# A change to a kernel

A Trainium2 kernel in Tile. Each change is traced through the code before it is run; then its result is given, and at the end why.

## The reference

~~~python
import numpy as np
import jax
import jax.numpy as jnp
def _softmax(x, axis=-1):
    return jax.nn.softmax(x, axis=axis)
def _gelu(x):
    return jax.nn.gelu(x, approximate=True)
def _silu(x):
    return jax.nn.silu(x)
def _sigmoid(x):
    return jax.nn.sigmoid(x)
def _layernorm(x, axis=-1, eps=1e-05):
    m = jnp.mean(x, axis=axis, keepdims=True)
    v = jnp.var(x, axis=axis, keepdims=True)
    return (x - m) / jnp.sqrt(v + eps)
def _scatter_add(tgt, idx, src, axis=0):
    return tgt.at[idx].add(src)
def _segment_sum(src, seg, n):
    return jax.ops.segment_sum(src, seg, n)
kernel_name = 'mk_gnn_resnorm_d1_gnn_r8_b32963'
def setup_inputs(seed: int=0):
    np.random.seed(seed)
    _w = jnp.asarray
    def _rec_inputs():
        import jax
        import jax.numpy as jnp
        _gk = jax.random.key(seed)
        x = -0.000202 + 1 * jax.random.normal(jax.random.fold_in(_gk, 1), (6250, 128), jnp.float32)
        src = jax.random.randint(jax.random.fold_in(_gk, 2), (100000,), 0, 6250, jnp.int32)
        dst = jax.random.randint(jax.random.fold_in(_gk, 3), (100000,), 0, 6250, jnp.int32)
        _o = jnp.argsort(dst, stable=True)
        src = src[_o]
        dst = dst[_o]
        edge_attr_4 = 0.000714719 + 1.00021 * jax.random.normal(jax.random.fold_in(_gk, 11), (100000, 4), jnp.float32)
        return (x, src, dst, edge_attr_4)
    x, src, dst, edge_attr_4 = _rec_inputs()
    def _L0_gnn_setup():
        import jax, jax.numpy as jnp
        import numpy as np
        N = 6250
        E = 100000
        H = 128
        ED = 4
        def layer_norm(x, g, b, eps=1e-05):
            mu = jnp.mean(x, axis=-1, keepdims=True)
            var = jnp.mean(jnp.square(x - mu), axis=-1, keepdims=True)
            return (x - mu) * jax.lax.rsqrt(var + eps) * g + b
        key = jax.random.key(seed)
        ks = jax.random.split(key, 12)
        def lin(k, fan_in, fan_out):
            bound = 1.0 / np.sqrt(fan_in)
            kw, kb = jax.random.split(k)
            W = jax.random.uniform(kw, (fan_in, fan_out), minval=-bound, maxval=bound, dtype=jnp.float32)
            b = jax.random.uniform(kb, (fan_out,), minval=-bound, maxval=bound, dtype=jnp.float32)
            return (W, b)
        node_features = jax.random.normal(ks[0], (N, H), dtype=jnp.float32)
        edge_index = jax.random.randint(ks[1], (2, E), 0, N, dtype=jnp.int32)
        edge_features = jax.random.normal(ks[2], (E, ED), dtype=jnp.float32)
        mW1, mb1 = lin(ks[3], 2 * H + ED, H)
        mW2, mb2 = lin(ks[4], H, H)
        uW1, ub1 = lin(ks[5], 2 * H, H)
        uW2, ub2 = lin(ks[6], H, H)
        ln_g = jnp.ones((H,), dtype=jnp.float32)
        ln_b = jnp.zeros((H,), dtype=jnp.float32)
        return {'node_features': node_features, 'edge_features': edge_features, 'mW1': mW1, 'mb1': mb1, 'mW2': mW2, 'mb2': mb2, 'uW1': uW1, 'ub1': ub1, 'uW2': uW2, 'ub2': ub2, 'ln_g': ln_g, 'ln_b': ln_b, 'edge_index': edge_index}
    _L0_gnn_all = _L0_gnn_setup()
    _L0_gnn_in = {k: v for k, v in _L0_gnn_all.items() if k in ('mW1', 'mb1', 'mW2', 'mb2', 'uW1', 'ub1', 'uW2', 'ub2', 'ln_g', 'ln_b')}
    del _L0_gnn_all
    return {'x': x, 'src': src, 'dst': dst, 'edge_attr_4': edge_attr_4, 'L0_gnn_mW1': _L0_gnn_in['mW1'], 'L0_gnn_mb1': _L0_gnn_in['mb1'], 'L0_gnn_mW2': _L0_gnn_in['mW2'], 'L0_gnn_mb2': _L0_gnn_in['mb2'], 'L0_gnn_uW1': _L0_gnn_in['uW1'], 'L0_gnn_ub1': _L0_gnn_in['ub1'], 'L0_gnn_uW2': _L0_gnn_in['uW2'], 'L0_gnn_ub2': _L0_gnn_in['ub2'], 'L0_gnn_ln_g': _L0_gnn_in['ln_g'], 'L0_gnn_ln_b': _L0_gnn_in['ln_b']}
def reference(x, src, dst, edge_attr_4, L0_gnn_mW1, L0_gnn_mb1, L0_gnn_mW2, L0_gnn_mb2, L0_gnn_uW1, L0_gnn_ub1, L0_gnn_uW2, L0_gnn_ub2, L0_gnn_ln_g, L0_gnn_ln_b):
    import jax
    import jax.numpy as jnp
    def _L0_gnn_ref(node_features, edge_features, mW1, mb1, mW2, mb2, uW1, ub1, uW2, ub2, ln_g, ln_b, edge_index):
        import jax, jax.numpy as jnp
        import numpy as np
        N = 6250
        E = 100000
        H = 128
        ED = 4
        def layer_norm(x, g, b, eps=1e-05):
            mu = jnp.mean(x, axis=-1, keepdims=True)
            var = jnp.mean(jnp.square(x - mu), axis=-1, keepdims=True)
            return (x - mu) * jax.lax.rsqrt(var + eps) * g + b
        src = edge_index[0]
        dst = edge_index[1]
        msg_in = jnp.concatenate([node_features[src], node_features[dst], edge_features], axis=1)
        h = jax.nn.silu(msg_in @ mW1 + mb1)
        messages = h @ mW2 + mb2
        aggregated = jax.ops.segment_sum(messages, dst, num_segments=N)
        upd_in = jnp.concatenate([node_features, aggregated], axis=1)
        u = jax.nn.silu(upd_in @ uW1 + ub1)
        updated = u @ uW2 + ub2
        return layer_norm(node_features + updated, ln_g, ln_b)
    edge_index = jnp.stack([src, dst])
    x = _layernorm(x + _L0_gnn_ref(x, edge_attr_4, L0_gnn_mW1, L0_gnn_mb1, L0_gnn_mW2, L0_gnn_mb2, L0_gnn_uW1, L0_gnn_ub1, L0_gnn_uW2, L0_gnn_ub2, L0_gnn_ln_g, L0_gnn_ln_b, edge_index), axis=-1)
    return x
~~~

## The kernel

This version passes the check below. Parts that the changes do not touch are left out, as marked.

~~~python
from contextlib import ExitStack
from bisect import bisect_right
from math import ceil, floor, prod, sqrt
import concourse.bass as bass
import concourse.tile as tile
from concourse import mybir
from concourse.masks import make_identity
from concourse._compat import with_exitstack
F32 = mybir.dt.float32
I32 = mybir.dt.int32
F16 = mybir.dt.float16
BF16 = mybir.dt.bfloat16
AF = mybir.ActivationFunctionType
OP = mybir.AluOpType
AX = mybir.AxisListType
ENG = mybir.EngineType
PSUM = bass.MemoryType.PSUM
DRAM = bass.MemoryType.DRAM
P = 128
EPS = 1e-5
IN_RANGE = "indices of nodes, which the reference takes to be in range"
@with_exitstack
def kernel_body(
    ctx: ExitStack,
    tc: tile.TileContext,
    x: bass.AP,
    src: bass.AP,
    dst: bass.AP,
    edge_attr: bass.AP,
    mW1: bass.AP,
    mb1: bass.AP,
    mW2: bass.AP,
    mb2: bass.AP,
    uW1: bass.AP,
    ub1: bass.AP,
    uW2: bass.AP,
    ub2: bass.AP,
    ln_g: bass.AP,
    ln_b: bass.AP,
    out: bass.AP,
):
    nc = tc.nc
    N, H = x.shape
    E, ED = edge_attr.shape
    assert H == P and mW1.shape[0] == 2 * H + ED
    NT = -(-N // P)
    NP = NT * P
    G = 8
    GE = G * P
    NG = -(-E // GE)
    assert NG <= P
    W = 80
    WS = 112
    NW = NP + W
    AW = 768
    K1 = W + ED
    RB = 14
# ... lines 58 to 64 stand in the diff
    NC = 10
    EC = E // NC
    EQ = 80
    EJ = EC // EQ
    TI = -(-E // P)
    SQ = 112
    SK = NG * G // SQ
    assert NG % RB == 0 and EC * NC == E and EJ * EQ == EC and SQ * SK == NG * G
    BN = 4
    batches = [(BN * k, BN) for k in range(NT // BN - 1)]
    rest_t = NT - BN * len(batches)
    batches += [(NT - rest_t, rest_t - 2), (NT - 2, 2)]
# ... lines 77 to 90 stand in the diff
        return listed.index(g)
    def stage_of(g):
        return next((j for j, l in enumerate(listed) if l >= g), len(listed))
    def x_stage(k):
        return stage_of(G * k - G - LEAD)
    def made_for(g):
        stage = stage_of(g - 4) - 1 if g in by_sort else turn_of(g) - LEAD
        return max(k for k in range(NB) if k < 2 or x_stage(k) + 2 < stage)
    def ahead(g, n):
        i = listed.index(g) + n
        return listed[i] if i < len(listed) else NG
    def window(b, half):
        def edge(node, sign):
            q = node * GE / N
            return q + sign * (sqrt(16 * max(q - q * q / GE, 0.0) + SLACK) + 1.5)
        lo = max(floor(edge(b * P, -1)), half * HB)
        hi = min(ceil(edge(min(b * P + P - 1, N - 1), 1)) + 1, half * HB + HB)
        return lo, hi
    consts = ctx.enter_context(tc.tile_pool(name="consts", bufs=1))
    dram = ctx.enter_context(tc.tile_pool(name="dram", bufs=1, space=DRAM))
    def groups(n, g):
        return [(i, min(g, n - i)) for i in range(0, n, g)]
    def tiles_of(g):
        return min(G, TI - g * G)
    def batch_of(g):
        return next(k for k in range(NB) if g <= last[k])
    def bcast(name, row):
        t = consts.tile([P, H], F32, name=name)
        nc.sync.dma_start(t, row.rearrange("(o f) -> o f", o=1).to_broadcast([P, H]))
        return t
    work_at, product_at = [0], [None]
    def counted(ins, to, share=1.0):
        work_at.append(work_at[-1] + share * max(P, prod(to.shape[1:])))
        product_at.append(ins)
    def matmul(to, *operands, share=1.0, **flags):
        counted(nc.tensor.matmul(to, *operands, **flags), to, share)
    def transpose(to, *operands):
        counted(nc.tensor.transpose(to, *operands), to)
    edges = ExitStack()
    edges.enter_context(tc.manual_schedule())
    kept = edges.enter_context(tc.tile_pool(name="kept", bufs=1))
    gath = edges.enter_context(tc.tile_pool(name="gath", bufs=AHEAD + 2))
    work = edges.enter_context(tc.tile_pool(name="edge", bufs=2))
    node = edges.enter_context(tc.tile_pool(name="node", bufs=2))
    ps = edges.enter_context(tc.tile_pool(name="edge_ps", bufs=2, space=PSUM))
    ps1 = edges.enter_context(tc.tile_pool(name="one_ps", bufs=1, space=PSUM))
    start = ExitStack()
    first = start.enter_context(tc.tile_pool(name="first", bufs=1, side="right"))
    def wide():
        return ps.tile([P, G, P], F32, name="pre")
    def narrow():
        return ps1.tile([P, 2 * P], F32, name="pt")
    def bank():
        return ps1.tile([P, BN, P], F32, name="pn")
    src_l = first.tile([SQ, SK, P], I32, name="src_l")
    nf_e = E // P
    nc.sync.dma_start(src_l[:, 0, :], src[: SQ * P].rearrange("(p c) -> p c", c=P))
    nf = N // P
    w1 = consts.tile([P, 2, H], F32, name="w1")
    xs, xT = {}, {}
    def load_x(eng, k, pool, **kw):
        i0, n = batches[k]
        xs[k] = pool.tile([P, BN, H], F32, **kw)
        if i0 + n > nf:
            nc.vector.memset(xs[k][:, nf - i0, :], 0.0)
            eng.dma_start(xs[k][: N - nf * P, nf - i0, :], x[nf * P :])
        n = min(n, nf - i0)
        eng.dma_start(
            xs[k][:, :n, :], x[i0 * P : (i0 + n) * P].rearrange("(i p) c -> p i c", p=P)
        )
    def load_first(k):
# ... lines 162 to 164 left out
        else:
            load_x(eng, k, first, name="xf", bufs=NX)
# ... lines 167 to 174 left out
    w_row_i = first.tile([P, W], I32, name="w_row_i")
    nc.gpsimd.iota(w_row_i, pattern=[[1, W]], base=0, channel_multiplier=0)
    p_row_i = first.tile([P, G], I32, name="p_row_i")
# ... lines 178 to 180 left out
    src_0 = first.tile([SQ, P], F32, name="src_0")
# ... lines 182 to 187 left out
    sd = dram.tile([4, QN * GE], F16, name="sd")
# ... lines 189 to 191 left out
    def fetch(g):
# ... lines 193 to 195 left out
        for i in range(tiles_of(g)):
            ins = nc.gpsimd.indirect_dma_start(
                out=rows[g][:, i, :],
                out_offset=None,
                in_=x if g < RAW else tab_a[:, :],
                in_offset=bass.IndirectOffsetOnAxis(ap=src_i[:, g, i : i + 1], axis=0),
            )
            if (g > RAW or g < RAW and G * g + i > 2) and i % 2 == 0:
                paced.append((ins, g, i))
    fetch(0)
    floor_i = first.tile([1, NG], I32, name="floor_i")
    ceil_i = first.tile([1, (NB + 1) * G], I32, name="ceil_i")
# ... lines 208 to 213 left out
    pos_i = first.tile([R, P], I32, name="pos_i")
    nc.gpsimd.iota(pos_i, pattern=[[P, P]], base=0, channel_multiplier=P * P)
    for g in range(1, RAW):
        fetch(g)
    b1 = bcast("b1", mb1)
    dst_l = first.tile([P, GE], I32, name="dst_l")
    full, rest = divmod(E, GE)
    low = full // 32 * 32
    if rest:
        nc.vector.memset(dst_l[low:NG], N)
    nc.sync.dma_start(dst_l[:low], dst[: low * GE].rearrange("(p j) -> p j", j=GE))
    for k in range(low, full):
# ... lines 226 to 234 left out
    A = kept.tile([P, NT, H], F32, name="A")
# ... lines 236 to 241 left out
    part_i = first.tile([P, 1], I32, name="part_i")
    nc.vector.tensor_scalar(part_i, p_row_i[:, 0:1], 2, None, op0=OP.logical_shift_right)
    part = consts.tile([P, 1], F32, name="part")
    nc.vector.tensor_scalar(part, part_i, -float(S0 // ED), None, op0=OP.add)
# ... lines 246 to 259 left out
        t, c = deg_at(g)
        return t[:, c : c + 1]
    rel = consts.tile([P, NG, G], F32, name="rel")
    base_p = consts.tile([P, NG], F32, name="base_p")
    base_i = consts.tile([1, NG], I32, name="base_i")
    off_i = consts.tile([1, NG], I32, name="off_i")
    bad_i = consts.tile([1, 1], I32, name="bad_i")
    rel_s = consts.tile([P, QN, G], F32, name="rel_s")
    apart = first.tile([R, 1], F32, name="apart")
    def to_row(col, n):
        pt = narrow()
        transpose(pt[0:1, :n], col, ident[:n, :n])
        return pt[0:1, :n]
    parts = {}
    def halves():
        return bank().rearrange("p i f -> p (i f)"), selected()
    def lists_1():
        base_c = first.tile([NG, 1], F32, name="base_c")
        nc.vector.tensor_copy(base_c, dst_l[:, 0:1])
        rel_n = first.tile([P, GE], F32, name="rel_n")[:NG]
        nc.vector.tensor_scalar(rel_n, dst_l, base_c, None, op0=OP.subtract)
        parts.update(base_c=base_c, rel_n=rel_n)
        nc.vector.memset(floor_i[:, 0:1], 0)
        nc.vector.memset(floor_i[:, last[NB - 2] + 1 :], batches[NB - 1][0] * P)
        nc.vector.memset(ceil_i[:, 84 + G // 2 :], batches[NB - 1][0] * P - W)
        nc.vector.memset(ceil_i[:, 92 + G // 2 :], NP)
        for g in range(NG):
            k = made_for(g)
            usual = (g + G // 2) // G
            if k < usual and g >= G:
                nc.vector.memset(
                    ceil_i[:, g + G // 2 : g + G // 2 + 1],
                    sum(n for _, n in batches[: k + 1]) * P - W,
                )
    def lists_2():
        n = G // 2
        to = rel.rearrange("c g i -> c i g")
        for h, pt in enumerate(halves()):
            for i in range(n):
                at = (h * n + i) * P
                transpose(
                    pt[:, i * NG : (i + 1) * NG], parts["rel_n"][:, at : at + P], ident[:NG, :NG]
                )
            nc.vector.tensor_copy(
                to[:, h * n : h * n + n, :], pt[:, : n * NG].rearrange("c (i g) -> c i g", g=NG)
            )
        base_f = first.tile([1, NG], F32, name="base_f")
        nc.vector.tensor_copy(base_f, to_row(parts["base_c"], NG))
        parts["base_f"] = base_f
    def lists_3():
        base_f = parts["base_f"]
        p_b = narrow()
        matmul(p_b[:, :NG], ones[0:1, :], base_f, start=True, stop=True)
        nc.vector.tensor_scalar(base_p, p_b[:, :NG], p_col, None, op0=OP.add)
        off = first.tile([1, NG], F32, name="off")
        nc.vector.tensor_copy(off, floor_i)
        nc.vector.tensor_sub(off, base_f, off)
        nc.vector.tensor_scalar(off_i, off, 0.0, float(AW - W), op0=OP.max, op1=OP.min)
        lim = first.tile([1, NG], F32, name="lim")
        nc.vector.tensor_copy(lim, ceil_i[:, G // 2 : G // 2 + NG])
        nc.vector.tensor_tensor(base_i, base_f, lim, op=OP.min)
        parts.update(off=off, lim=lim)
    def rest_of_sources():
        src_n = first.tile([SQ, SK, P], F32, name="src_n")
        nc.vector.tensor_copy(src_n[:, : SK - 1], src_l[:, 1:])
        k0 = 1
        for n, pt in zip((4, SK - 5), halves()):
            for k in range(n):
# ... lines 328 to 352 stand in the diff
    ea_l = {}
    def attributes(c):
        t = turn.tile([EQ, EJ * ED], F32, name="ea_l")
        chunk = edge_attr[c * EC : (c + 1) * EC]
        nc.sync.dma_start(t, chunk.rearrange("(q j) d -> q (j d)", q=EQ))
        ea_l[c] = t
    def attribute_rows(c):
        t = turn.tile([EQ, ED, EJ], F32, name="ea_t")
        nc.scalar.copy(t, ea_l.pop(c).rearrange("q (j d) -> q d j", d=ED))
        to = ea_d[:, c * EC : (c + 1) * EC]
        nc.scalar.dma_start(to.rearrange("d (q j) -> q d j", q=EQ), t)
    def destinations(g):
        near[g] = work.tile([P, GE], I32, name="near")[:W]
        n = min(GE, E - g * GE)
        if n < GE:
            nc.vector.memset(near[g][:, n:], N)
        nc.sync.dma_start(
            near[g][:, :n],
            dst[g * GE : g * GE + n].rearrange("(o e) -> o e", o=1).to_broadcast([W, n]),
        )
    def by_node(t):
        return t[:NP].rearrange("(i p) f -> p i f", p=P)
    def turned_x(k, pt, pool, **kw):
        n = batches[k][1]
        for i in range(n):
            transpose(pt[:, i, :], xs[k][:, i, :], ident)
        xT[k] = pool.tile([P, BN * P], F32, **kw)
        nc.scalar.copy(xT[k][:, : n * P], pt[:, :n, :].rearrange("p i f -> p (i f)"))
    def product(k, part, pm):
        n = batches[k][1]
        for i in range(n):
            matmul(
                pm[:, i, :], xT[k][:, i * P : (i + 1) * P], w1[:, part, :], start=True, stop=True
            )
    def make_b(k):
        i0, n = batches[k]
        pm = bank()
        product(k, 1, pm)
        tb = node.tile([P, BN, H], F32, name="o")
        nc.vector.tensor_add(tb[:, :n], pm[:, :n], b1[:, None, :].to_broadcast([P, n, H]))
        nc.sync.dma_start(by_node(tab_b)[:, i0 : i0 + n, :], tb[:, :n])
    def make_a(k, pm):
        i0, n = batches[k]
        product(k, 0, pm)
        nc.vector.tensor_copy(A[:, i0 : i0 + n], pm[:, :n])
        nc.sync.dma_start(by_node(tab_a)[:, i0 : i0 + n, :], A[:, i0 : i0 + n])
    def turned_first(k):
        pt = wide()
        if k < 2:
            turned_x(k, pt, node, name="xT", bufs=3)
        else:
            turned_x(k, pt, first, name="xT", bufs=2)
        return pt
    nc.vector.memset(src_l[:, SK - 1, :], 0)
    kf = (nf_e - SQ) // SQ
    nc.sync.dma_start(
        src_l[:, 1 : 1 + kf, :],
        src[SQ * P : (1 + kf) * SQ * P].rearrange("(k p c) -> p k c", p=SQ, c=P),
    )
    q0 = nf_e - (1 + kf) * SQ
    if q0:
        nc.sync.dma_start(
            src_l[:q0, SK - 1, :],
            src[(1 + kf) * SQ * P : nf_e * P].rearrange("(p c) -> p c", c=P),
        )
    if E % P:
        nc.sync.dma_start(
            src_l[q0 : q0 + 1, SK - 1, : E - nf_e * P],
# ... lines 421 to 428 left out
    def fill_ends():
        zeros = first.tile([W, H], F32, name="zeros")
        nc.vector.memset(zeros, 0.0)
        nc.sync.dma_start(tab_b[NP:NW], zeros)
        pad = first.tile([ED, NG * GE - E], F32, name="pad")
# ... lines 434 to 457 left out
    def merged():
        pt = narrow()
        transpose(pt[:, :H], w2, ident)
        w2t = first.tile([P, H], F32, name="w2t")
        nc.scalar.copy(w2t, pt[:, :H])
        pw = narrow()
        matmul(pw[:, :H], w2t, u1[:, 1, :], start=True, stop=True)
        nc.scalar.copy(wc, pw[:, :H])
        pb = narrow()
        matmul(pb[0:1, :H], mb2_col, u1[:, 1, :], start=True, stop=True)
        nc.scalar.copy(bc_row, pb[0:1, :H])
# ... lines 469 to 483 left out
    def load_bases(g):
        for to, of, eng, top in ((bases, base_i, ENG.SP, NP), (offs, off_i, ENG.DVE, AW - W)):
            _, vals = nc.values_load_multi_w_load_instructions(
# ... lines 487 to 494 left out
    def load(g):
# ... lines 496 to 500 left out
        nc.sync.dma_start(mv[turn_of(g) % NM][:W], tab_b[bass.ds(bases[g], W), :])
        nc.sync.dma_start(stbuf[turn_of(g) % NST][W:K1], ea_d[:, g * GE : (g + 1) * GE])
    oh, pre, xg, h_s = {}, {}, {}, {}
    def matrices(g):
# ... lines 505 to 507 left out
        nc.vector.tensor_scalar(
            stbuf[turn_of(g) % NST][:W],
# ... lines 510 to 513 left out
            op1=OP.add,
            accum_out=deg_col(g),
        )
        oh[g] = ohbuf[turn_of(g) % NST]
# ... lines 518 to 523 left out
    def turned_rows(g):
# ... lines 525 to 528 left out
        xg[g] = first.tile([P, G, P], F32, name="xg", bufs=2)
        nc.scalar.copy(xg[g], px)
    def before_rows(g):
        if g >= NG:
            return
        raw = g < RAW
        pre[g] = wide()
        st = stbuf[turn_of(g) % NST].rearrange("k (i c) -> k i c", i=G)
        for i in range(tiles_of(g)):
            matmul(
                pre[g][:, i, :], st[:, i, :], mv[turn_of(g) % NM], start=True, stop=not raw
# ... lines 540 to 545 left out
    def hidden(g):
# ... lines 547 to 549 left out
        h = hbuf[turn_of(g) % 2]
        p = pre.pop(g)
        if g < RAW:
# ... lines 553 to 558 left out
    def sums(g):
        n = tiles_of(g)
        h, o = h_s.pop(g) if g in h_s else hbuf[turn_of(g) % 2], oh.pop(g)
# ... lines 562 to 575 left out
    def open_batch(k):
# ... lines 577 to 579 left out
        if k:
            width = batches[k - 1][1] * P
            c0 = AW - width
            nc.scalar.copy(acc[k][:, :c0], acc[k - 1][:, width:])
            nc.scalar.copy(deg[k][:, :c0], deg[k - 1][:, width:])
        nc.scalar.copy(acc[k][:, c0:], zero.to_broadcast([P, AW - c0]))
        nc.scalar.copy(deg[k][:, c0:], zero[0:1].to_broadcast([1, AW - c0]))
# ... lines 587 to 595 left out
    def add(g, pt):
# ... lines 597 to 628 left out
        py = bank()
# ... lines 630 to 667 left out
    def node_z(k, r):
        n = batches[k][1]
        y, z = y_sb.pop(k), z_sb[k]
        for i in range(n):
            nc.vector.scalar_tensor_tensor(
                z[:, i, :], y[:, i, :], r[:, 0, i : i + 1], z[:, i, :], op0=OP.mult, op1=OP.add
# ... lines 674 to 704 left out
    def turned_lists():
        picked = first.tile([P, QN, G], F32, name="picked")
        nc.vector.tensor_copy(picked, src_i[:, Q0 : Q0 + QN * QD : QD, :])
        pt = narrow()
        transpose(pt[:R, :P], picked.rearrange("c q i -> c (q i)"), ident)
        again = first.tile([P, QN, G], F32, name="picked")
        nc.vector.tensor_copy(again, rel[:, Q0 : Q0 + QN * QD : QD, :])
        transpose(pt[:R, P:], again.rearrange("c q i -> c (q i)"), ident)
        return pt
    def sort_steps():
        src_q = first.tile([R, P], I32, name="src_q")
        rel_i = first.tile([R, P], I32, name="rel_i")
        sign = first.tile([R, 5], F32, name="sign")
        keys = first.tile([R, 2, P], F32, name="keys")
        rel_q = first.tile([R, P], F32, name="rel_back")
        natural = first.tile([R, P], F32, name="natural")
# ... lines 721 to 723 left out
        def make():
# ... lines 725 to 728 left out
            bit = first.tile([R, 3], I32, name="bit")
            for k in range(3):
                nc.vector.tensor_scalar(
                    bit[:, k : k + 1], p_row_i[:R, 0:1], k, 1,
                    op0=OP.logical_shift_right, op1=OP.bitwise_and,
                )
            nc.vector.tensor_scalar(sign[:, :3], bit, 2.0, -1.0, op0=OP.mult, op1=OP.add)
            nc.vector.tensor_tensor(sign[:, 3:], sign[:, 0:2], sign[:, 1:3], op=OP.mult)
            nc.vector.tensor_scalar(src_q, pt[:R, :P], float(GE), None, op0=OP.add)
            nc.vector.tensor_copy(rel_i, pt[:R, P:])
# ... lines 739 to 742 left out
                natural.bitcast(I32), src_q, 18, rel_i,
                op0=OP.logical_shift_left, op1=OP.bitwise_or,
            )
            nc.vector.tensor_copy(keys[:, 0], natural)
        at = [0]
        def stage(d, turn, last):
            of = keys[:, at[0]]
            at[0] = 1 - at[0]
            to = natural if last else keys[:, at[0]]
            for u, op in ((0, OP.min), (1, OP.max)):
                nc.vector.tensor_tensor(cut(to, d, u), cut(of, d, 0), cut(of, d, 1, turn), op=op)
        def signed(s):
            nc.vector.tensor_scalar(natural, natural, sign[:, s : s + 1], None, op0=OP.mult)
        def across(x, turn):
            other = rel_q
            nc.vector.stream_shuffle(other, natural, [p ^ x for p in range(32)])
            nc.vector.scalar_tensor_tensor(
                natural, other[:, ::-1] if turn else other, -1.0, natural, op0=OP.mult, op1=OP.max
            )
        def plain():
            nc.vector.tensor_scalar(keys[:, at[0]], natural, sign[:, 0:1], None, op0=OP.mult)
        todo = [make]
        for level in range(1, 11):
            if level > 7:
                x = (1 << (level - 7)) - 1
                plan = [(x, True, level - 8)] + [(1 << k, False, k) for k in range(level - 9, -1, -1)]
                s = None
                for x, turn, k in plan:
                    todo.append(lambda c=k if s is None else 3 + k: signed(c))
                    s = k
                    todo.append(lambda x=x, turn=turn: across(x, turn))
                todo.append(plain)
            top = min(level, 7) - 1
            for d in range(top, -1, -1):
                turn = level <= 7 and d == top and d > 0
                last = level >= 7 and d == 0
                todo.append(lambda d=d, turn=turn, last=last: stage(d, turn, last))
        def spread():
            k = natural.bitcast(I32)
            U = first.tile([R, 4, P], I32, name="fields")
            for f, (by, mask) in enumerate(((18, GE - 1), (10, P - 1), (7, G - 1), (0, P - 1))):
                nc.vector.tensor_scalar(
                    U[:, f, :], k, by, mask, op0=OP.logical_shift_right, op1=OP.bitwise_and
                )
            V = first.tile([R, 4, P], F16, name="fields16")
            nc.vector.tensor_copy(V, U)
            nc.sync.dma_start(sd.rearrange("f (p c) -> p f c", c=P), V)
            nc.vector.tensor_copy(rel_q, U[:, 3])
        def turned_back():
            pt = narrow()
            transpose(pt[:, :R], rel_q, ident[:R, :R])
            nc.vector.tensor_copy(rel_s.rearrange("c q i -> c (q i)"), pt[:, :R])
        def distance():
            node_i = first.tile([R, P], I32, name="node_i")
            nc.vector.tensor_scalar(
                node_i, natural.bitcast(I32), 18, None, op0=OP.logical_shift_right
            )
            q = keys[:, 0]
            nc.vector.tensor_scalar(
                q, node_i, -float(GE), GE / N, op0=OP.add, op1=OP.mult
            )
            d = natural
            nc.vector.scalar_tensor_tensor(
                d, pos_i, -1.0 / P, q, op0=OP.mult, op1=OP.add
            )
            nc.vector.tensor_mul(d, d, d)
            s = rel_i.bitcast(F32)
            nc.vector.tensor_scalar(s, q, 16.0 / GE, -16.0, op0=OP.mult, op1=OP.add)
# ... lines 811 to 817 stand in the diff
        t = {
            "O": lambda: pool.tile([P, G // 2, HB], BF16, name="O", bufs=3),
            "sc": lambda: pool.tile([P, 2, GE], F16, name="sc"),
            "ar": lambda: pool.tile([P, GE], F16, name="ar"),
            "h": lambda: pool.tile([P, G, H], F32, name="h_s"),
            "hT": lambda: pool.tile([P, HB], F32, name="hT", bufs=2),
        }
        t["Oc"] = pool.tile([P, GE], F32, name="Oc")
        t["st"] = pool.tile([P, GE], F32, name="st_s")
        t["mv"] = pool.tile([P, H], F32, name="mv_s")
        t["at"] = pool.tile([P, P], F32, name="at_s")
        nc.vector.memset(t["st"][S0 - 32 : S0], 0.0)
        nc.vector.memset(t["mv"][S0 - 32 : S0], 0.0)
        nc.vector.memset(t["at"][:, :S0], 0.0)
        t["low"] = pool.tile([P, NT, H], BF16, name="A_low")
        t["first"] = pool.tile([P, G + 1, 2, H], BF16, name="A_high")
        for i in range(G):
            nc.sync.dma_start(t["mv"][S0 + ED * i : S0 + ED * i + ED], mW1[2 * H :])
        sel.append(t)
    now = {}
    A_16 = A.rearrange("p i f -> p (i f)").bitcast(BF16).rearrange("p (i s f) -> p i s f", s=2, f=H)
    def parts_of(b):
# ... lines 840 to 855 stand in the diff
        need_bases(g)
        now["sc"] = t["sc"]()
        nc.sync.dma_start(
            now["sc"], sd[0:2, cols].rearrange("(o f) e -> o f e", o=1).to_broadcast([P, 2, GE])
        )
        now["ar"] = t["ar"]()
        nc.sync.dma_start(now["ar"][:W], sd[3:4, cols].to_broadcast([W, GE]))
        nc.sync.dma_start(now["ar"][S0:], sd[2:3, cols].to_broadcast([P - S0, GE]))
        nc.sync.dma_start(
            t["at"][:, S0:],
            edge_attr[g * GE : (g + 1) * GE].rearrange("(c a) d -> c (a d)", a=G),
        )
        nc.sync.dma_start(t["mv"][:W], tab_b[bass.ds(bases[g], W), :])
    def sorted_matrices(g):
        t = sel[0]
        nc.vector.tensor_scalar(
            t["st"][:W],
            now["ar"][:W],
            p_col[:W],
            0.0,
            op0=OP.is_equal,
            op1=OP.add,
            accum_out=deg_col(g),
        )
        nc.vector.tensor_scalar(t["Oc"], now["sc"][:, 1], p_col, None, op0=OP.is_equal)
    def picks(c):
        half, r0 = c // 2, c % 2 * (G // 2)
        O = sel[0]["O"]()
        key = now["sc"][:, 0, half * HB : (half + 1) * HB]
        for j in range(G // 2):
            r = r0 + j
            if j < 2:
                nc.vector.tensor_scalar(
                    O[:, j], key, p_rows[:, r : r + 1], None, op0=OP.is_equal
                )
            else:
                nc.scalar.activation(O[:, j], key, AF.Square, bias=p_less[:, r : r + 1])
        nc.scalar.activation(O[:, 2:], O[:, 2:], AF.Relu, bias=ones[:, 0:1], scale=-1.0)
        now[c] = O
    def selected():
        return ps1.tile([P, HB], F32, name="po")
    def attribute_part(half):
        t = sel[0]
        cols = slice(half * HB, (half + 1) * HB)
        px = bank().rearrange("p i f -> p (i f)")
        matmul(px, t["at"], t["Oc"][:, cols], start=True, stop=True)
        nc.vector.scalar_tensor_tensor(
            t["st"][S0:, cols], now["ar"][S0:, cols], part[S0:], px[S0:],
            op0=OP.is_equal, op1=OP.mult,
        )
    def begin_half(half):
        t = sel[0]
        now["po"] = selected()
        matmul(
            now["po"], t["mv"], t["st"][:, half * HB : (half + 1) * HB], start=True, stop=False
        )
    def select(c):
        half, r0 = c // 2, c % 2 * (G // 2)
        O, po = now.pop(c), now["po"]
        todo = []
        for b in range(NT):
            if r0 <= b % G < r0 + G // 2:
                lo, hi = window(b, half)
                if lo < hi:
                    todo.append((b, lo - half * HB, hi - half * HB))
        for i, (b, lo, hi) in enumerate(todo):
            for a in parts_of(b):
                last_one = c % 2 == 1 and i == len(todo) - 1 and a.tensor is sel[0]["low"].tensor
# ... lines 924 to 927 left out
    def sorted_hidden(half):
        now["hT", half] = sel[0]["hT"]()
        nc.scalar.activation(now["hT", half], now.pop("po"), AF.Silu)
    def turned_hidden(g, half):
        if half == 0:
            h_s[g] = sel[0]["h"]()
# ... lines 934 to 937 left out
        nc.scalar.copy(
# ... lines 939 to 956 left out
    def sorted_before(j):
        for k in by_sort:
            if stage_of(k) == j:
                add(k, sums(k))
# ... lines 961 to 965 left out
                begin_half(0)
                select(0)
                select(1)
                sorted_hidden(0)
            if d == 2:
                turned_hidden(k, 0)
                begin_half(1)
                select(2)
            if d == 1:
                select(3)
                sorted_hidden(1)
                sorted_oh(k)
    def sorted_behind(j):
        for k in by_sort:
            d = stage_of(k) - j
            if d == 4:
                attribute_part(1)
        for k in by_sort:
            d = stage_of(k) - j
            if d == 5:
                sorted_matrices(k)
            if d in (5, 4, 3, 2):
                picks(5 - d)
    def tables():
        steps = []
        def b_first(k):
            make_b(k)
            destinations(k)
        stages = [lists_1, lists_2, lists_3, rest_of_sources]
        stages += [lambda k=k: b_first(k) for k in range(2)]
        pt = {0: turned_first(0)}
        for k in range(NB):
            if k + 1 < NB:
                pt[k + 1] = turned_first(k + 1)
                if 2 + NX <= k + 1 + NX < NB:
                    load_first(k + 1 + NX)
            make_a(k, pt.pop(k)[:, BN:])
            for step in fills[2 * k : 2 * k + 2]:
                step()
            if k == 4:
                attributes(0)
            if k == 6:
                attribute_rows(0)
            if k >= LISTS and k - LISTS < len(stages):
                stages[k - LISTS]()
            elif k >= LISTS:
                if not steps:
                    steps, turned_back = sort_steps()
                for step in steps[:3]:
                    step()
                steps = steps[3:]
        return steps, turned_back
    todo, turned_back = tables()
    tables_end = work_at[-1]
    open_batch(0)
    for g in range(2):
        load(g)
        matrices(g)
    load(2)
    for g in range(2):
        turned_rows(g)
    before_rows(0)
    hidden(0)
    for j, g in enumerate(listed):
        begun[g] = work_at[-1]
        if g == 2:
            weights()
        if g == 5:
# ... lines 1034 to 1044 stand in the diff
                attributes(c)
            if j == at + 1:
                attribute_rows(c)
        sorted_ahead(j)
        sorted_first(j)
        if g + AHEAD >= RAW:
            fetch(ahead(g, AHEAD))
        if g + 2 < RAW:
# ... lines 1053 to 1058 stand in the diff
                step()
            todo = todo[n:]
        if g == last[NB - 2] + 1:
            node_y(NB - 2)
        before_rows(ahead(g, 1))
        if g == last[NB - 2] + 1:
            r = inverse(0, 2 * BN, NB - 2)
            node_z(NB - 2, r)
            node_o(NB - 3, r)
        hidden(ahead(g, 1))
        if g == NG - 1:
# ... lines 1070 to 1075 stand in the diff
        if g == last[NB - 2]:
            node_u(NB - 2)
    k = NB - 1
    n = batches[k][1]
    node_u(k)
    junk = node.tile([P, 1], F32, name="junk", bufs=1)
    nc.scalar.activation(junk, eps, AF.Sqrt)
    node_y(k)
    r = inverse(0, BN + batches[k - 1][1], k)
    node_z(k, r)
    node_o(k - 1, r)
    node_o(k, inverse(BN, BN + n))
# ... lines 1088 to 1095 stand in the diff
            k = bisect_right(turns, t) - 1
            share = (t - turns[k]) / (turns[k + 1] - turns[k])
            until = begun[knots[k]] + share * (begun[knots[k + 1]] - begun[knots[k]])
        tc.add_manual_dep(
            ins.ins,
            product_at[bisect_right(work_at, until) - 1].ins.name,
            mybir.DependencyInfo(mybir.DependencyClass.Sync, mybir.DependencyReason.DATA),
            reason="gathers go on with the products",
        )
    edges.close()
    ub2_b, g_b, b_b = late["ub2"], late["g"], late["b"]
    def update(pool, acc, deg, x_sb, xT):
        with ExitStack() as nodes:
            keep = nodes.enter_context(tc.tile_pool(name=f"keep{pool}", bufs=1))
            work = nodes.enter_context(tc.tile_pool(name=f"node{pool}", bufs=2))
            ps = nodes.enter_context(tc.tile_pool(name=f"node_ps{pool}", bufs=2, space=PSUM))
            y = keep.tile([P, NT, H], F32, name="y")
            mv = keep.tile([P, NT, 2], F32, name="mv")
            BG = 4
            def moments(dst_mv, v):
                st = work.tile([P, 6], F32, name="st")
                nc.vector.bn_stats(st, v)
                nc.vector.bn_aggr(dst_mv, st)
            for i0, n in groups(NT, BG):
                cols = slice(i0 * P, (i0 + n) * P)
                ps_a = ps.tile([P, BG * P], F32, name="ps_a")
                nc.tensor.matmul(ps_a[:, : n * P], w2, acc[:, cols], start=True, stop=False)
                nc.tensor.matmul(ps_a[:, : n * P], mb2_row, deg[:, cols], start=False, stop=True)
                aT = work.tile([P, BG * P], F32, name="aT")
                nc.vector.tensor_copy(aT[:, : n * P], ps_a[:, : n * P])
                ps_u = ps.tile([P, BG * P], F32, name="ps_u")
                nc.tensor.matmul(ps_u[:, : n * P], u1[:, 0, :], xT[:, cols], start=True, stop=False)
                nc.tensor.matmul(
                    ps_u[:, : n * P], u1[:, 1, :], aT[:, : n * P], start=False, stop=True
                )
                uT = work.tile([P, BG, P], F32, name="uT")
                nc.scalar.activation(
                    uT[:, :n].rearrange("p i f -> p (i f)"), ps_u[:, : n * P], AF.Silu, bias=ub1_col
                )
                ps_y = ps.tile([P, BG, H], F32, name="ps_y")
                for i in range(n):
                    nc.tensor.matmul(ps_y[:, i, :], uT[:, i, :], u2, start=True, stop=True)
                xu = work.tile([P, BG, H], F32, name="xu")
                nc.gpsimd.tensor_add(
                    xu[:, :n], x_sb[:, i0 : i0 + n, :], ub2_b[:, None, :].to_broadcast([P, n, H])
                )
                nc.vector.tensor_add(y[:, i0 : i0 + n, :], ps_y[:, :n], xu[:, :n])
                for i in range(n):
                    moments(mv[:, i0 + i, :], y[:, i0 + i, :])
            def inv_std(m, n):
                r = work.tile([P, 2, n], F32, name="r")
                nc.scalar.activation(r[:, 0, :], m[:, :, 1], AF.Sqrt, bias=eps)
                nc.vector.reciprocal(r[:, 0, :], r[:, 0, :])
                nc.vector.scalar_tensor_tensor(
                    r[:, 1, :], m[:, :, 0], -1.0, r[:, 0, :], op0=OP.mult, op1=OP.mult
                )
                return r
            def store(tile_, i0, n):
                m = min(i0 + n, nf) - i0
                if m > 0:
                    nc.sync.dma_start(
                        out[i0 * P : (i0 + m) * P].rearrange("(i p) f -> p i f", p=P),
                        tile_[:, :m],
                    )
                if i0 + n > nf:
                    nc.sync.dma_start(out[nf * P :], tile_[: N - nf * P, nf - i0, :])
            BO = 7
            for i0, n in groups(NT, BO):
# ... lines 1164 to 1195 left out
    with tc.If(bad > 0):
        with tc.tile_pool(name="all", bufs=1) as whole:
            x_sb = whole.tile([P, NT, H], F32, name="x_sb")
# ... lines 1199 to 1208 left out
            with tc.tile_pool(name="turned", bufs=2, space=PSUM) as turned:
                for i in range(NT):
# ... lines 1211 to 1214 left out
def general(tc, tab_a, tab_b, src_i, rel, base_p, ea_d, p_col, ident, mW1, acc, deg):
    nc = tc.nc
    NP, H = tab_a.shape
    _, NG, G = src_i.shape
    ED = ea_d.shape[0]
    GE = G * P
# ... lines 1221 to 1223 left out
    with ExitStack() as es:
# ... lines 1225 to 1237 left out
        nc.vector.tensor_scalar(spare, p_col, float(SPARE), None, op0=OP.add)
# ... lines 1239 to 1243 left out
        nc.vector.tensor_tensor(
            dst_f, rel, base_b[:, :, None].to_broadcast([P, NG, G]), op=OP.add
# ... lines 1246 to 1249 left out
        with tc.For_i(0, NG, 1) as g:
# ... lines 1251 to 1277 left out
            for i in range(G):
# ... lines 1279 to 1283 left out
                before = keep.tile([P, P], F32, name="before")
                nc.vector.tensor_mul(before, same, below)
                n_before = keep.tile([P, 1], F32, name="n_before")
                nc.vector.tensor_reduce(n_before, before, AX.X, OP.add)
# ... lines 1288 to 1298 left out
                nc.gpsimd.indirect_dma_start(
# ... lines 1300 to 1303 left out
                    compute_op=OP.add,
# ... lines 1305 to 1341 left out
~~~

## The check

Each version is built for the chip and then run in the instruction-level simulator with its race detector on. The run must end, and the outputs must be finite and agree with the reference within bounds. A version can fail by a data race, a semaphore race, a deadlock, NaN or inf, wrong values, a read of memory that it has not written, or a refusal by the build. The simulator fills memory that was never written with NaN and refuses most reads of bytes that still belong to an earlier tile. Tile gives a tile its slot at its first write; tiles of one tag take their slots in the order in which the code first writes them, while other ready work may be reordered; a deadlock over slots is found when the kernel is built.

## Change 1, to the kernel above

~~~diff
--- before.py
+++ after.py
@@ -58,7 +58,6 @@
     AHEAD = 4
     LEAD = 3
     PACE = 3.5
-    NEAR = 2.5
     RAW = 5
     NM = 4
     NST = 3
@@ -77,14 +76,15 @@
     NB = len(batches)
     last = [G * k + G for k in range(NB - 2)] + [NG - 4, NG - 1]
     assert rest_t == 5 and last[NB - 3] == NG - 10
-    Q0, QD, QN = 17, 5, 16
+    Q0, QD, QN = 15, 5, 16
     by_sort = {Q0 + QD * q: q for q in range(QN)}
     listed = [g for g in range(NG) if g not in by_sort]
     R = QN * G
-    SORTED = Q0 - 9
+    SORTED = Q0 - 7
     S0 = 96
     HB = GE // 2
     SLACK = 400.0
+    SPLIT = ((0, 1), (1, 3), (3, 5), (5, 6))
     LISTS = 3
     assert R % 32 == 0 and W <= S0 and S0 + G * ED == P and listed[RAW] == RAW
     def turn_of(g):
@@ -328,25 +328,31 @@
                 transpose(pt[:, k * SQ : (k + 1) * SQ], src_n[:, k0 - 1 + k, :], ident[:SQ, :SQ])
             nc.vector.tensor_copy(src_s[:, k0 * SQ : (k0 + n) * SQ], pt[:, : n * SQ])
             k0 += n
-    def checks(rel_n, base_f, off, lim, apart):
-        far = first.tile([NG, 2], F32, name="far")
-        nc.vector.tensor_reduce(far[:, 0:1], rel_n, AX.X, OP.max)
-        nc.vector.tensor_reduce(far[:, 1:2], rel_n, AX.X, OP.min)
-        mid = (W - 1) / 2
+    mid = (W - 1) / 2
+    def check_1():
+        parts["far"] = first.tile([NG, 2], F32, name="far")
+        nc.vector.tensor_reduce(parts["far"][:, 0:1], parts["rel_n"], AX.X, OP.max)
+    def check_2():
+        far = parts["far"]
+        nc.vector.tensor_reduce(far[:, 1:2], parts["rel_n"], AX.X, OP.min)
         nc.vector.tensor_scalar(far, far, -mid, None, op0=OP.add)
         nc.vector.tensor_mul(far, far, far)
         nc.vector.tensor_reduce(far[:, 0:1], far, AX.X, OP.max)
-        worst = first.tile([1, 5], F32, name="worst")
-        nc.vector.tensor_reduce(worst[:, 4:5], to_row(apart, R), AX.X, OP.max)
-        nc.vector.tensor_scalar(worst[:, 4:5], worst[:, 4:5], -SLACK, None, op0=OP.add)
-        nc.vector.tensor_reduce(worst[:, 0:1], to_row(far[:, 0:1], NG), AX.X, OP.max)
-        nc.vector.tensor_scalar(worst[:, 0:1], worst[:, 0:1], -mid * mid, None, op0=OP.add)
+    def check_3():
+        off, lim = parts["off"], parts["lim"]
+        worst = parts["worst"] = first.tile([1, 5], F32, name="worst")
         nc.vector.tensor_reduce(worst[:, 1:2], off, AX.X, OP.min)
         nc.vector.tensor_scalar(worst[:, 1:2], worst[:, 1:2], -1.0, None, op0=OP.mult)
         nc.vector.tensor_reduce(worst[:, 2:3], off, AX.X, OP.max)
         nc.vector.tensor_scalar(worst[:, 2:3], worst[:, 2:3], float(W - AW), None, op0=OP.add)
-        nc.vector.tensor_sub(lim, base_f, lim)
+        nc.vector.tensor_sub(lim, parts["base_f"], lim)
         nc.vector.tensor_reduce(worst[:, 3:4], lim, AX.X, OP.max)
+    def check_4():
+        worst = parts["worst"]
+        nc.vector.tensor_reduce(worst[:, 4:5], to_row(apart, R), AX.X, OP.max)
+        nc.vector.tensor_scalar(worst[:, 4:5], worst[:, 4:5], -SLACK, None, op0=OP.add)
+        nc.vector.tensor_reduce(worst[:, 0:1], to_row(parts["far"][:, 0:1], NG), AX.X, OP.max)
+        nc.vector.tensor_scalar(worst[:, 0:1], worst[:, 0:1], -mid * mid, None, op0=OP.add)
         nc.vector.tensor_reduce(worst[:, 0:1], worst, AX.X, OP.max)
         nc.vector.tensor_scalar(bad_i, worst[:, 0:1], 0.0, None, op0=OP.is_gt)
     turn = edges.enter_context(tc.tile_pool(name="turn", bufs=1))
@@ -811,7 +817,7 @@
             nc.vector.tensor_mul(s, s, q)
             nc.vector.tensor_add(d, d, s)
             nc.vector.tensor_reduce(apart, d, AX.X, OP.max)
-        return todo + [spread, distance], turned_back
+        return todo + [spread, distance, check_1, check_2, check_3, check_4], turned_back
     sel = []
     def prepare():
         pool = edges.enter_context(tc.tile_pool(name="sel", bufs=1, side="right"))
@@ -840,16 +846,21 @@
         t = sel[0]
         upper = t["first"][:, b] if b < G + 1 else A_16[:, b - G - 1]
         return upper[:, 0], upper[:, 1], t["low"][:, b]
-    def split(c):
-        t = sel[0]
+    def piece(c):
         b0 = c * G + min(c, 1)
-        n = G + 1 if c == 0 else G
-        upper = t["first"] if c == 0 else A_16[:, b0 - G - 1 :]
-        a = A[:, b0 : b0 + n]
-        nc.scalar.copy(upper[:, :n, 0], a)
-        nc.vector.tensor_sub(a, a, upper[:, :n, 0])
-        nc.scalar.copy(upper[:, :n, 1], a)
-        nc.vector.tensor_sub(t["low"][:, b0 : b0 + n], a, upper[:, :n, 1])
+        n = G if c else G + 1
+        upper = sel[0]["first"] if c == 0 else A_16[:, b0 - G - 1 : b0 - 1]
+        return A[:, b0 : b0 + n], upper, sel[0]["low"][:, b0 : b0 + n]
+    def split_high(c):
+        a, upper, _ = piece(c)
+        nc.scalar.copy(upper[:, :, 0], a)
+    def split_middle(c):
+        a, upper, _ = piece(c)
+        nc.vector.tensor_sub(a, a, upper[:, :, 0])
+        nc.scalar.copy(upper[:, :, 1], a)
+    def split_low(c):
+        a, upper, low = piece(c)
+        nc.vector.tensor_sub(low, a, upper[:, :, 1])
     def load_sorted(g):
         t, q = sel[0], by_sort[g]
         cols = slice(q * GE, (q + 1) * GE)
@@ -1034,11 +1045,11 @@
             merged()
         if g == SORTED:
             turned_back()
-            checks(parts["rel_n"], parts["base_f"], parts["off"], parts["lim"], apart)
             start.close()
             prepare()
-        if SORTED <= g < SORTED + 6:
-            split(g - SORTED)
+        pieces = range(*SPLIT[g - SORTED]) if 0 <= g - SORTED < len(SPLIT) else ()
+        for c in pieces:
+            split_high(c)
         for c in range(1, NC):
             at = stage_of(max(1, c * EC // GE - 9))
             if j == at:
@@ -1053,6 +1064,8 @@
             turned_rows(g + 2)
         load(ahead(g, LEAD))
         matrices(ahead(g, 2))
+        for c in pieces:
+            split_middle(c)
         if g < SORTED:
             n = -(-len(todo) // (SORTED - g))
             for step in todo[:n]:
@@ -1070,6 +1083,8 @@
             with_b(NB - 1)
             node_x(NB - 1)
         sorted_before(j)
+        for c in pieces:
+            split_low(c)
         add(g, sums(g))
         sorted_behind(j)
         node_stage(j)
@@ -1088,8 +1103,7 @@
     knots = [g for g in listed if g <= Q0 + 1 or g - 1 in by_sort or g > max(by_sort)]
     turns = [turn_of(g) for g in knots]
     for ins, g, i in paced:
-        t = turn_of(g) + i / G
-        t -= (PACE if g < NG - 2 else PACE - 1) + NEAR * max(0.0, 1 - (t - RAW - 1) / (2 * RAW))
+        t = turn_of(g) + i / G - (PACE if g < NG - 2 else PACE - 1)
         if g < RAW:
             until = tables_end * (G * g + i - 2) / (RAW * G - 2)
         else:
~~~

### Trace

Step 1. The hunks, in order.
- `NEAR` goes; the last hunk no longer uses it in the pacing of gathers.
- `Q0` 17 to 15, `SORTED = Q0 - 7`, new `SPLIT`. This touches `by_sort`, `listed`, slices of `rel` and `src_i`, and the limits in `ceil_i`.
- `checks` becomes `check_1` to `check_4`, over `far`, `worst`, `lim`, `bad_i` and PSUM tag `pt`.
- The four checks join the `sort_steps` list.
- `split(c)` becomes `piece`, `split_high`, `split_middle`, `split_low`, over `A`, its BF16 view `A_16`, and `sel` tiles `A_low` and `A_high`.
- The main loop calls the three parts in three separate loops over `pieces`; the `checks` call goes.
- The pacing formula loses its NEAR term.

Step 2. Constants. NT = 49, NG = 98, NB = 13. `by_sort` is 15, 20, ..., 90 and `SORTED` is 8, as before. `Q0 : Q0 + QN * QD : QD` is 15:95:5, 16 columns inside 98. `listed[5] == 5` holds. Groups 94, 95 and 97, on which the main loop tests, stay in `listed`.

Step 3. Do the new limits in `ceil_i` cut off real bases?
- First sorted group, g=15: stage 10, `made_for` 2, equal to the usual 2.
- g=20: stage 14 while `x_stage(3)+2` = 15, so `made_for` 2 and limit 12*128-80 = 1456, against a base near 1280.
- g=45: stage 34 against 34, so 5; limit 2992, base near 2880, spread about 10.
- g=85: limit 5552, base near 5440.
- g=92, now listed: turn 76, stage 73 against 73, so 11; limit 5936, base near 5888, spread about 5.
No limit cuts, and a cut would only raise `bad`, which selects the general path.

Step 4. Are the checks' inputs alive and written? `distance` writes `apart` before `check_1..4`. `lists_1` and `lists_3` put `rel_n`, `base_f`, `off` and `lim` into `parts` at k = 3 and 5. The list is drained at g=7, since n = -(-len // 1), before `start.close()` at g=8. `check_4` writes columns 4 and 0 of `worst`; `check_3` wrote 1, 2 and 3; the reduce over all five follows. Each `to_row` tile is consumed by its reduce before the next `narrow()`. `turned_back` needs `rel_q`, written in `spread` and touched by no check. This part holds.

Step 5. Is splitting over before the first selection? `SPLIT` gives g=8: piece 0; g=9: 1, 2; g=10: 3, 4; g=11: 5. The guards of the first `select` are partly left out. The old code split through g=13 with the first sorted stage at 17; the new one ends at 11 with it at 15, the same distance. `load_sorted`'s stage is not printed either; `made_for` puts it at `stage_of(g - 4) - 1` = 10, after `prepare` at 8.

Step 6. Where do the pieces live? `piece(c)` with c >= 1 has b0 = 8c+1 and n = 8.
- Piece 1: a = A rows 9..16, upper = A_16 rows 0..7.
- Piece 2: a = rows 17..24, upper = rows 8..15.
- Piece 3: a = rows 25..32, upper = rows 16..23.
- Piece 4: a = rows 33..40, upper = rows 24..31.
`A_16` is `A` bitcast, so row i with s=0 is the first 256 bytes of A row i (fp32 features 0..63), and s=1 is the last 256. The upper of piece c therefore lies over `a` of piece c-1. It may be written only after the low part of c-1 has been taken. The removed `split` did all four operations of one piece before the next.

Step 7. Does the new order keep that? At g=8 only piece 0 runs, whose upper is `A_high`, a separate tile; its low ends in that iteration. At g=9, `pieces` is range(1, 3):
- `split_high(1)`: A_16[0:8, s=0] takes the high of rows 9..16. Rows 0..7 are free.
- `split_high(2)`: A_16[8:16, s=0] takes the high of rows 17..24. This overwrites features 0..63 of A rows 9..15, which piece 1 has not yet subtracted from.
- `split_middle(1)`: `nc.vector.tensor_sub(a, a, upper[:, :, 0])` reads rows 9..16. In rows 9..15 each of the first 64 fp32 words is now two bf16 values of rows 18..24. It writes the differences back in place, destroying the high of piece 2 there.
- `split_middle(2)` subtracts that destroyed high and writes s=1 of rows 8..15, over features 64..127 of piece 1, before `split_low(1)` reads them.
Dependency tracking can only keep this program order; no semaphore restores the lost bytes. Pieces 3 and 4 at g=10 repeat it. The decomposition of blocks 9..15 is certainly wrong.

Step 8. Finite or not? After `split_middle(1)`, A_16[9:16, s=0] holds halves of fp32 differences. Odd positions hold the upper halves, ordinary numbers. Even positions hold the low 16 mantissa bits read as bf16, and `split_middle(2)` and `parts_of` both use them as numbers. The low half of x begins as the bf16 pattern of an even feature. A has standard deviation about sqrt(128/(3*260)) = 0.4, so about 1.4% of entries lie in magnitude 1 to 2, with exponent field 0111 1111. Subtracting a high value whose exponent is two or more smaller changes bits 15 and 14 of the low half, and often gives 1111 1111: inf or NaN. Over 7*64*128 = 57344 such halves, on the order of a hundred follow, besides those from shifts.

Step 9. Do they reach a result? `parts_of(b)` for b = 18..24 returns `upper[:, 0]` from A_16 rows 9..15. `select` multiplies these blocks with one-hot columns. A zero times NaN or inf is NaN, so one bad entry spoils its whole feature row over the window. `sorted_hidden` applies Silu, and the result goes on through the sums to nodes. Even before that, `a - upper` with inf makes inf in `A`, and the following subtraction makes NaN. The `bad` flag does not look at A, so the general path does not replace this.

Step 10. The pacing hunk only moves `until` later for early gathers. Its instruction is chosen from `product_at` by position, and at g < RAW the `tables_end` branch is unchanged. A gather in stage j for j+4, delayed 3.5 turns before its own turn, still waits on products before its consumer. Lines near it are partly left out; no cycle shows.

Step 11. Weighing. The limits, the checks and the stage distances hold. The interleaving of pieces 1 with 2, and 3 with 4, is a certain overwrite on every schedule. By itself it gives wrong numbers. Because raw mantissa halves are read as bf16 and pass through matmuls with zeros, the forecast is that NaN or inf appears first, with finite wrong values the less likely form.

Verdict before the run: it produces NaN or inf (chance of passing: 3 in 100).

### Result

The version produced NaN or inf.

~~~text
NonfiniteError: A_265 has 90 nan elements, 0.06866455078125%
~~~

## Trying a fix

Step 7 found this fault. The message's 90 nan elements at 0.06866 percent make 131072, which is P * G * H: the size of an eight-block view from `piece(c)`. That fits step 8's estimate for `split_middle(2)`. Each `split_low` must precede the next `split_high`.

~~~diff
--- before.py
+++ after.py
@@ -1049,5 +1049,5 @@
             prepare()
         pieces = range(*SPLIT[g - SORTED]) if 0 <= g - SORTED < len(SPLIT) else ()
-        for c in pieces:
+        for c in pieces[:1]:
             split_high(c)
         for c in range(1, NC):
@@ -1065,6 +1065,9 @@
         load(ahead(g, LEAD))
         matrices(ahead(g, 2))
-        for c in pieces:
+        for c in pieces[:1]:
             split_middle(c)
+            split_low(c)
+        for c in pieces[1:]:
+            split_high(c)
         if g < SORTED:
             n = -(-len(todo) // (SORTED - g))
@@ -1084,5 +1087,6 @@
             node_x(NB - 1)
         sorted_before(j)
-        for c in pieces:
+        for c in pieces[1:]:
+            split_middle(c)
             split_low(c)
         add(g, sums(g))
~~~

Each piece now ends before the next writes over its rows; `SPLIT`, holding at most two pieces per group, still finishes at g=11. Slices of a range or of the empty tuple are valid. No tile or byte of space is added, and dependencies run only backwards in program order. What remains is a second fault that the NaN hid, in the moved sorted groups, the left-out `select` guards or the later pacing of gathers; steps 3, 4 and 10 make that less likely. Chance of passing: 84 in 100.

The patched version passed the check.

The run confirms that ordering the pieces cures the overwrite; the patched version was not run on a chip. It gives up part of the spread in all four groups: the first or only piece's middle and low parts share one point. In groups with two pieces the second's high part moves there, and its middle and low parts share the last point. Ending the first piece in the top loop, before the second's high part, would also keep the order (not run). The forecast's "dependencies run only backwards in program order" fails for paced gathers: `tc.add_manual_dep` can make one wait on a later-written product.

## Why change 1 failed

The deciding rule is that, for `c` from 1, program order must put the last read of piece `c-1` before the first write through `upper` of piece `c`, because `A_16` is a view of `A`. The old `split(c)` kept it by doing all four operations on one piece per iteration. The order itself is wrong here, so a chip would also compute corrupted values (not run).

The trace in hindsight. The forecast and the cause were right. Step 7 decided it by running `range(1, 3)` through the three loops, and step 8 turned the overwrite into NaN by following the low halves into `split_middle(2)`. Its estimate "on the order of a hundred follow" covered inf and NaN together. One detail of step 4 is false: `base_f` is put into `parts` by `lists_2` at k = 4, not by `lists_1` or `lists_3`. It is still written before the checks, so the step's conclusion stands. Step 5 partly rested on unprinted `select` guards, and step 10's claim of no cycle on partly printed pacing lines; the patched version keeps that pacing and the same `SPLIT`, and its pass supports both.

To carry over. When an in-place split into pieces is broken into phases that interleave the pieces, write out which rows each piece's output overlays, and check that the earlier piece's last read of those rows comes before the later piece's first write over them in program order.
